# A change to a kernel

A Trainium2 kernel in Tile for eight cores. Each change is traced through the code before it is run; then its result is given, and at the end why.

## The inputs

From the reference program:

~~~python
kernel_name = 'mk_recurrent_d1_jaxref_r4_c70a21'
~~~

The reference program's inputs, by name, type and shape, before any split over the cores:

~~~text
L0_attn_x: bfloat16 [4, 1024, 256]
L0_attn_W_q: bfloat16 [256, 256]
L0_attn_W_k: bfloat16 [256, 256]
L0_attn_W_v: bfloat16 [256, 256]
L0_attn_W_o: bfloat16 [256, 256]
L0_ffn_wqkv: bfloat16 [2, 256, 1536]
L0_ffn_q_scale: bfloat16 [2, 64]
L0_ffn_k_scale: bfloat16 [2, 64]
L0_ffn_wo: bfloat16 [2, 512, 256]
L0_ffn_ln_g: bfloat16 [2, 256]
L0_ffn_ln_b: bfloat16 [2, 256]
L0_ffn_w1: bfloat16 [2, 256, 1364]
L0_ffn_b1: bfloat16 [2, 1364]
L0_ffn_w2: bfloat16 [2, 682, 256]
L0_ffn_b2: bfloat16 [2, 256]
~~~

## The kernel

This version passes the check below. Parts that the changes do not touch are left out, as marked.

~~~python
import contextlib
import ml_dtypes
import numpy as np
from concourse import bass, mybir
from concourse.kernels.custom_comms.operand import DstId, remote_transfer
from concourse.kernels.custom_comms.subchip_allgather import plan
from concourse.libnrt import TRN2_NUM_CORES_PER_NODE, PhysicalAddress, get_dma_mask_from_physical, logical_to_physical_core_id
BF = mybir.dt.bfloat16
F32 = mybir.dt.float32
AF = mybir.ActivationFunctionType
ALU = mybir.AluOpType
ENG = mybir.EngineType
GROUPS = [list(range(8))]
HID = 682
LN_EPS = 1e-5
DH = 64
SEGS = [[(1, 0, 2, 0), (3, 2, 2, 256)], [(0, 0, 1, 0), (2, 1, 2, 128), (4, 3, 1, 384)]]
def input_shard_spec():
    return {
        "L0_attn_x": (("core_a", "core_b"), None, None),
        "L0_attn_W_q": ("hbm", None),
        "L0_attn_W_k": ("hbm", None),
        "L0_attn_W_v": ("hbm", None),
    }
def _tables():
    half = np.arange(0, DH, 2, dtype=np.float64)
    inv = 1.0 / 10000.0 ** (half / DH)
    t = np.arange(-128, 512, dtype=np.float64)
    fr = t[:, None] * inv[None, :]
    base = (half + 0.4 * DH) / (1.4 * DH)
    sc = base[None, :] ** ((t[:, None] - 192.0) / 64.0)
    cos, sin = np.cos(fr), np.sin(fr)
    cols = [(cos * sc).T[:, 128:], (sin * sc).T[:, 128:], (cos / sc).T, (sin / sc).T]
    return np.concatenate(cols, 1).astype(ml_dtypes.bfloat16)
def _consts():
    out = np.zeros((128, 512), np.float32)
    p = np.arange(128)
    out[:, 0:128] = np.eye(128)
    out[:, 128:256] = np.eye(128) - 1.0 / 256.0
    out[:, 256:384] = np.where(p[None, :] > p[:, None], -1e30, 0.0)
    out[:, 384:512] = p[:, None] // 32 == p[None, :] // 32
    return out.astype(ml_dtypes.bfloat16)
def gather(tc, every, fin, blocks):
    NODE = TRN2_NUM_CORES_PER_NODE
    same = plan(2, 0) == plan(2, 1)
    with tc.collective(replica_groups=GROUPS, shared_outs=[every[:]], sems=4, alternate_barrier_sems=True) as cc:
        for b in blocks:
            for arm in tc.SwitchCoreId([ENG.Pool], n=NODE if same else 4 * NODE):
                node = arm.node_id_4 & 1
                first = arm.logical % NODE // 8 * 8
# ... lines 51 to 53 left out
                masks = [get_dma_mask_from_physical(c, cores[0]) for c in cores]
                cc.remote_dma_fused([remote_transfer(dst_ids=[DstId(rid=pa.rid, pnc=pa.pnc)], dma_engine_mask=masks[me], remote_sem=cc.sems[b].sem, src=fin[:, b, :], dst=every[:, b, me, :])])
                for n in range(4) if b == 3 and me == 0 else ():
                    cc.wait_inc(cc.sems[n], sum(m.bit_count() for m in masks), acquire=[every[:, n]])
def chunk(c):
    return (c * 128, 128 if c < 5 else 42)
def kernel(tc, ins, outs):
    nc = tc.nc
    sel_np = np.zeros((8, 128, 2), np.float32)
    sel_np[1::2, :, 0] = 1.0
    consts = (nc.inline_tensor(sel_np.reshape(8 * 128, 2), name="sel_tab"), nc.inline_tensor(_tables(), name="rot_tab"), nc.inline_tensor(_consts(), name="cst_tab"))
    pids = (nc.vector.partition_id(), nc.sync.partition_id())
    with tc.tile_pool(name="chk", bufs=1) as chk:
        unsafe = program(tc, ins, outs, consts, pids, chk)
        with tc.If(unsafe != 0):
            program(tc, ins, outs, consts, pids, None)
def program(tc, ins, outs, consts, pids, chk):
# ... lines 71 to 73 left out
    mmul = nc.tensor.matmul
    sel_d, tab_d, cst_d = consts
    pid_v, pid_s = pids
    exact = chk is None
    if not exact:
        rcs = chk.tile([128, 128], F32, name="rcs")
        rok = chk.tile([128, 128], F32, name="rok")
        cnt = chk.tile([128, 1], F32, name="cnt")
        cntb = chk.tile([128, 1], BF, name="cntb")
        cnts = chk.tile([128, 8, 1], BF, name="cnts")
        bad = chk.tile([1, 8], F32, name="bad")
        badi = chk.tile([1, 1], mybir.dt.int32, name="badi")
    with contextlib.ExitStack() as ctx:
        E = ctx.enter_context
        cst = E(tc.tile_pool(name="cst", bufs=1))
        wk = E(tc.tile_pool(name="wk", bufs=2))
        psS = E(tc.psum_pool(name="psS", bufs=3))
        psA = E(tc.psum_pool(name="psA", bufs=1))
        psM = E(tc.psum_pool(name="psM", bufs=1))
        E(tc.manual_schedule(engines={ENG.Activation, ENG.DVE, ENG.PE, ENG.Pool}))
        def mm():
            return psM.tile([128, 512], F32, name="mm", tag="mm")
        def mmb():
            return psM.tile([128, 1024], BF, name="mmb", tag="mm")
        def S2():
            return psS.tile([128, 2, 512], F32, name="S2", tag="S2")
        def S2b():
            return psS.tile([128, 2, 1024], BF, name="S2b", tag="S2")
        def rsqrt(dst, src, bias):
            nc.scalar.activation(dst, src, AF.Ln, bias=bias)
            nc.scalar.activation(dst, dst, AF.Exp, scale=-0.5)
        nc.scalar.preload_act_table_set("natural_log_exp_and_others")
        wsrc = cst.tile([128, 512], BF, name="wsrc")
        nc.gpsimd.memset(wsrc[:], 0.5)
        def pre(p, n):
            for _ in range(n):
                mmul(p, wsrc[:, 0:128], wsrc[:], start=True, stop=True)
        hv = pid_v % 2
        half = cst.tile([128, 1], BF, name="half")
        nc.vector.tensor_copy(half[:], wsrc[:, bass.ds(hv * 256, 1)])
        epsc = cst.tile([128, 1], F32, name="epsc")
        nc.gpsimd.memset(epsc[:], LN_EPS)
        tiny = cst.tile([128, 1], F32, name="tiny")
        nc.gpsimd.memset(tiny[:], 1e-30)
        xs = cst.tile([128, 8, 256], BF, name="xs")
# ... lines 119 to 121 left out
        cons = cst.tile([128, 512], BF, name="cons")
        nc.sync.dma_start(out=cons[:], in_=cst_d[:, :])
        ident, cen, negM, heads = cons[:, 0:128], cons[:, 128:256], cons[:, 256:384], cons[:, 384:512]
        wA = {}
        for n in ("q", "k", "v"):
            wA[n] = cst.tile([128, 256], BF, name="wA" + n)
            nc.scalar.dma_start(out=wA[n][:], in_=ins["L0_attn_W_" + n][:, :])
        wrot = [cst.tile([128, 2, 2, 2, 8, 32], BF, name=f"wrot{l}", tag="wrot") for l in range(2)]
        wqkv = [cst.tile([128, 2, 1536], BF, name=f"wqkv{l}", tag="wqkv") for l in range(2)]
        wo = [cst.tile([128, 4, 256], BF, name=f"wo{l}") for l in range(2)]
        w1 = [cst.tile([128, 2, 2 * HID], BF, name=f"w1{l}") for l in range(2)]
        w2 = [cst.tile([128, 6, 256], BF, name=f"w2{l}") for l in range(2)]
        rowt = cst.tile([33, 4 * 256 + 2 * HID], BF, name="rowt")
        rows = [rowt[0:1, :], rowt[32:33, :]]
        qks = [cst.tile([128, 128], BF, name=f"qks{l}") for l in range(2)]
        tab = cst.tile([128, 2304], BF, name="tab")
        tabq = [cst.tile([128, 2, 2, 512], BF, name=f"tabq{l}", tag="tabq") for l in range(2)]
        tabk = [cst.tile([128, 2, 2, 640], BF, name=f"tabk{l}", tag="tabk") for l in range(2)]
        woA = cst.tile([128, 2, 256], BF, name="woA")
        sel = cst.tile([128, 2], F32, name="sel")
        def load_qkv(l, eng):
            eng.dma_start(out=qks[l][:, 0:64], in_=ins["L0_ffn_q_scale"][l : l + 1, :].to_broadcast([128, 64]))
            eng.dma_start(out=qks[l][:, 64:128], in_=ins["L0_ffn_k_scale"][l : l + 1, :].to_broadcast([128, 64]))
            if l == 0:
                for i in range(4):
                    eng.dma_start(out=tab[32 * i : 32 * i + 32, :], in_=tab_d[:, :])
            eng.dma_start(out=wqkv[l][:], in_=ins["L0_ffn_wqkv"][l].rearrange("(k p) n -> p k n", p=128))
        def load_rest(l, eng):
            eng.dma_start(out=wo[l][:], in_=ins["L0_ffn_wo"][l].rearrange("(k p) n -> p k n", p=128))
            eng.dma_start(out=rows[l][:, 0:256], in_=ins["L0_ffn_ln_g"][l : l + 1, :])
            eng.dma_start(out=rows[l][:, 256:512], in_=ins["L0_ffn_ln_b"][l : l + 1, :])
            eng.dma_start(out=rows[l][:, 512:768], in_=ins["L0_ffn_b2"][l : l + 1, :])
            eng.dma_start(out=rows[l][:, 1024 : 1024 + 2 * HID], in_=ins["L0_ffn_b1"][l : l + 1, :])
            eng.dma_start(out=w1[l][:], in_=ins["L0_ffn_w1"][l].rearrange("(k p) n -> p k n", p=128))
            eng.dma_start(out=w2[l][:, 0:5, :], in_=ins["L0_ffn_w2"][l, 0:640].rearrange("(k p) n -> p k n", p=128))
            eng.dma_start(out=w2[l][0:42, 5, :], in_=ins["L0_ffn_w2"][l, 640:682])
# ... lines 158 to 163 left out
        WT = {n: cst.tile([128, 2, 2, 4, 32], BF, name="WT" + n) for n in ("q", "k")}
        for n in ("q", "k"):
            nc.gpsimd.memset(WT[n][:], 0.0)
        xnT = cst.tile([128, 2, 129 + 1024], BF, name="xnT")
        nc.gpsimd.memset(xnT[:, :, 0:129], 0.0)
        VA = cst.tile([128, 8, 8, 17], BF, name="VA")
        nc.gpsimd.memset(VA[:, :, :, 16:17], 1.0)
        ones = cst.tile([128, 64], BF, name="ones")
        nc.gpsimd.memset(ones[:], 1.0)
        zrow = cst.tile([33, 128], BF, name="zrow")
        nc.gpsimd.memset(zrow[:], 0.0)
        inv256 = cst.tile([128, 128], BF, name="inv256")
        nc.gpsimd.memset(inv256[:], 1.0 / 256.0)
        ncen = cst.tile([128, 128], BF, name="ncen")
        nc.gpsimd.memset(ncen[:], -1.0 / 256.0)
        WTv = cst.tile([128, 2, 128], BF, name="WTv")
        QT = cst.tile([128, 2, 1024], BF, name="QT")
        KT = cst.tile([128, 2, 1024], BF, name="KT")
        KM = cst.tile([128, 4, 2, 1024], BF, name="KM", tag="KM")
        for i in range(2):
            nc.gpsimd.memset(KM[:].bitcast(F32)[:, :, :, 256 * i : 256 * i + 256], 0.0)
        woT = cst.tile([128, 3, 256], BF, name="woT")
        oA = cst.tile([128, 8, 2, 4, 16], BF, name="oA")
        oP = cst.tile([128, 512], BF, name="oP")
        def k_apart(half):
            for j in range(4):
                r, t = slice(32 * j, 32 * j + 32), slice(512 * half, 512 * half + 512)
                nc.gpsimd.tensor_copy(KM[r, j, :, t], KT[r, :, t])
        def a_prep():
            pt = S2b()
            for i, n in enumerate(("k", "q", "v")):
                for k in range(2):
                    nc.tensor.transpose(pt[:, 0, 256 * i + 128 * k : 256 * i + 128 * k + 128], wA[n][:, 128 * k : 128 * k + 128], ident)
            for i, n in enumerate(("k", "q", "v")):
                for k in range(2):
                    v = pt[:, 0, 256 * i + 128 * k : 256 * i + 128 * k + 128]
                    if n == "v":
                        nc.scalar.copy(out=WTv[:, k, :], in_=v)
                    else:
                        nc.scalar.copy(out=WT[n][:, k, :, :, 0:16], in_=v.rearrange("p (g h d) -> p g h d", g=2, h=4))
        def a_qkv():
            half = 0
            tok = slice(129 + 512 * half, 129 + 512 * half + 512)
            for n, dst in (("k", KT), ("q", QT)):
                S = S2()
                for g in range(2):
                    for k in range(2):
                        mmul(S[:, g, :], WT[n][:, k, g].rearrange("p a b -> p (a b)"), xnT[:, k, tok], start=(k == 0), stop=(k == 1))
                nc.scalar.copy(out=dst[:, :, 512 * half : 512 * half + 512], in_=S[:])
                if n == "k":
                    k_apart(0)
            yield
            p = mm()
            for b in range(4):
                for k in range(2):
                    mmul(p[:, 128 * b : 128 * b + 128], xnT[:, k, 129 + 512 * half + 128 * b : 257 + 512 * half + 128 * b], WTv[:, k, :], start=(k == 0), stop=(k == 1))
            nc.scalar.copy(out=VA[:, 4 * half : 4 * half + 4, :, 0:16], in_=p[:].rearrange("p (n h d) -> p n h d", n=4, h=8))
        def a_qkv1():
            tok = slice(641, 1153)
            for n, dst in (("k", KT), ("q", QT)):
                for g in range(2):
                    p = psA.tile([128, 512], F32, name="kq", tag="acc")
                    for k in range(2):
                        mmul(p[:], WT[n][:, k, g].rearrange("p a b -> p (a b)"), xnT[:, k, tok], start=(k == 0), stop=(k == 1))
                    nc.scalar.copy(out=dst[:, g, 512:1024], in_=p[:])
                    if n == "k" and g == 1:
                        k_apart(1)
                    yield
            p = psA.tile([128, 512], F32, name="v", tag="acc")
            for b in range(4):
                for k in range(2):
                    mmul(p[:, 128 * b : 128 * b + 128], xnT[:, k, 641 + 128 * b : 769 + 128 * b], WTv[:, k, :], start=(k == 0), stop=(k == 1))
            nc.scalar.copy(out=VA[:, 4:8, :, 0:16], in_=p[:].rearrange("p (n h d) -> p n h d", n=4, h=8))
        def a_units(depth):
            pend = []
            def group(qh, g):
                acc, nk = [], 4 * qh + 4
                def pv(kb, hp, P):
                    if not acc:
                        acc.append(psA.tile([128, 4, 4, 17], F32, name="acc", tag="acc"))
                    for j in range(2):
                        jj = 2 * hp + j
                        for q in range(max(0, kb - 4 * qh), 4):
                            mmul(acc[0][:, q, jj, :], P[:, j, 128 * q : 128 * q + 128], VA[:, kb, 4 * g + jj, :], start=(kb == 0 and jj == 0 and q == 0), stop=(kb == nk - 1 and jj == 3 and q == 3))
                    if (kb, hp) == (nk - 1, 1):
                        u0 = 64 + 32 * qh + 16 * g
                        rc = wk.tile([128, 16], F32, name="rcA") if exact else rcs[:, u0 : u0 + 16]
                        rc = rc[:, 0:16].rearrange("p (a b) -> p a b", a=4)
                        nc.vector.reciprocal(rc.unsqueeze(3), acc[0][:, :, :, 16:17])
                        nc.vector.tensor_tensor(oA[:, 4 * qh : 4 * qh + 4, g], acc[0][:, :, :, 0:16], rc.unsqueeze(3).to_broadcast([128, 4, 4, 16]), op=ALU.mult)
                return pv
            for qh in range(2):
                for g in range(2):
                    nk = 4 * qh + 4
                    pv = group(qh, g)
                    if exact:
                        nmA = wk.tile([128, 4, 4], BF, name="nmA")
                        for q in range(4):
                            n = 128 * (4 * qh + q + 1)
                            for jj in range(4):
                                r = slice(32 * jj, 32 * jj + 32)
                                S = S2()
                                lhs = QT[r, g, 512 * qh + 128 * q : 512 * qh + 128 * q + 128]
                                for b in range((n + 511) // 512):
                                    w = min(512, n - 512 * b)
                                    last = n <= 512 * b + 512
                                    mmul(S[:, b, 0:w], lhs, KT[r, g, 512 * b : 512 * b + w], start=True, stop=not last)
                                    if last:
                                        mmul(S[:, b, w - 128 : w], ident, negM, start=False, stop=True)
                                mx = wk.tile([128, 1], F32, name="mx")
                                nc.vector.tensor_reduce(mx[:], S[:].rearrange("p a b -> p (a b)")[:, 0:n], axis=mybir.AxisListType.X, op=ALU.max)
                                nc.vector.tensor_scalar(nmA[:, q, jj : jj + 1], mx[:], -1.0, None, op0=ALU.mult)
                    for kb in range(nk):
                        q0 = max(0, (kb - 4 * qh) * 128)
                        for hp in range(2):
                            S = S2()
                            for j in range(2):
                                jj = 2 * hp + j
                                mmul(S[:, j, q0:512], KM[:, jj, g, 128 * kb : 128 * kb + 128], QT[:, g, 512 * qh + q0 : 512 * qh + 512], start=True, stop=not exact)
                                for q in range(q0 // 128, 4) if exact else ():
                                    mmul(S[:, j, 128 * q : 128 * q + 128], nmA[:, q, jj : jj + 1].to_broadcast([128, 128]), ident, start=False, stop=(q == 3))
                            P = wk.tile([128, 2, 512], BF, name="PA", bufs=depth + 2)
                            nc.scalar.activation(P[:, :, q0:512], S[:, :, q0:512], AF.Exp, scale=0.25)
                            if kb >= 4 * qh:
                                v = P[:, :, q0 : q0 + 128]
                                nc.gpsimd.affine_select(v, v, pattern=[[0, 2], [1, 128]], base=0, channel_multiplier=-1, compare_op=ALU.is_ge, fill=0.0)
                            pend.append((pv, kb, hp, P))
                            if len(pend) > depth:
                                f, *a = pend.pop(0)
                                f(*a)
                            yield
            for f, *a in pend:
                f(*a)
        mv8 = cst.tile([128, 8, 2], F32, name="mv8")
        nm8 = cst.tile([128, 8], F32, name="nm8")
        rs8 = cst.tile([128, 8], F32, name="rs8")
        xn8 = cst.tile([128, 8, 256], BF, name="xn8", tag="h")
        def ln_stats(i):
            st = wk.tile([128, 6], F32, name="st")
            nc.vector.bn_stats(st[:], xs[:, i, :])
            nc.vector.bn_aggr(mv8[:, i, :], st[:])
        def ln_rs(g):
            rs = rs8[:, 4 * g : 4 * g + 4]
            rsqrt(rs, mv8[:, 4 * g : 4 * g + 4, 1], epsc[:])
            nc.vector.scalar_tensor_tensor(nm8[:, 4 * g : 4 * g + 4], mv8[:, 4 * g : 4 * g + 4, 0], -1.0, rs, op0=ALU.mult, op1=ALU.mult)
        def ln_xn(i, act):
            if act:
                nc.scalar.activation(xn8[:, i, :], xs[:, i, :], AF.Identity, scale=rs8[:, i : i + 1], bias=nm8[:, i : i + 1])
            else:
                nc.vector.tensor_scalar(xn8[:, i, :], xs[:, i, :], mv8[:, i, 0:1], rs8[:, i : i + 1], op0=ALU.subtract, op1=ALU.mult)
        def ln_tr(g, act, n):
            pt = S2b()
            for i in range(4 * g, 4 * g + 4):
                for k in range(2):
                    c = 512 * k + 128 * (i - 4 * g)
                    nc.tensor.transpose(pt[:, 0, c : c + 128], xn8[:, i, k * 128 : k * 128 + 128], ident)
            o, v = xnT[:, :, 129 + g * 512 : 641 + g * 512], pt[:, 0, :].rearrange("p (k t) -> p k t", k=2)
            if act:
                nc.scalar.copy(out=o, in_=v)
            else:
                nc.vector.tensor_copy(o, v)
            pre(S2()[:, 0, :], n)
        qc = [cst.tile([128, 4], F32, name=f"qc{l}") for l in range(2)]
        gb = [cst.tile([128, 6], F32, name=f"gb{l}") for l in range(2)]
        b1c = [cst.tile([128, 12], F32, name=f"b1c{l}") for l in range(2)]
        def prep_rot(l):
            wv = wqkv[l][:, :, 0:1024].rearrange("p k (i h s d) -> p k i h s d", i=2, h=8, s=2)
            for r in range(2):
                for k in range(2):
                    nc.gpsimd.tensor_copy(wrot[l][:, k, :, r], wv[:, k, :, :, r])
        def prep_scales(l):
            pc = mm()
            for i in range(4):
                for j in range(4):
                    mmul(pc[32 * j : 32 * j + 32, i : i + 1], qks[l][0:1, 32 * i : 32 * i + 32], ones[0:1, 0:1], start=True, stop=True, tile_position=(0, 32 * j))
            nc.vector.tensor_copy(qc[l][:], pc[:, 0:4])
            for i, t in enumerate((tabq[l], tabk[l])):
                n = 512 + 128 * i
                for cs in range(2):
                    for r in range(2):
                        nc.vector.tensor_scalar(t[:, cs, r, :], tab[:, 1024 * i + n * cs : 1024 * i + n * cs + n], qc[l][:, 2 * i + r : 2 * i + r + 1], None, op0=ALU.mult)
        def prep_ffn(l):
            o1 = ones[32 * l : 32 * l + 1, 0:1]
            S = S2()
# ... lines 348 to 352 left out
            lnb = wk.tile([128, 2], BF, name="lnb")
# ... lines 354 to 363 left out
        def pair_exchange(recv, send):
            NODE = TRN2_NUM_CORES_PER_NODE
            same = plan(2, 0) == plan(2, 1)
            with tc.collective(replica_groups=GROUPS, shared_outs=[recv], sems=1, alternate_barrier_sems=True) as cc:
                for arm in tc.SwitchCoreId([ENG.Pool], n=NODE if same else 4 * NODE):
                    me = arm.logical % NODE
                    peer = logical_to_physical_core_id(me ^ 1, arm.node_id_4 & 1, trn_type="TRN2")
                    mask = get_dma_mask_from_physical(arm.pa.phys, peer)
                    pa = PhysicalAddress.from_phys(peer)
                    cc.remote_dma_fused([remote_transfer(dst_ids=[DstId(rid=pa.rid, pnc=pa.pnc)], dma_engine_mask=mask, remote_sem=cc.sems[0].sem, src=send(me % 2), dst=recv)])
                cc.wait_inc(cc.sems[0], 16, acquire=[recv])
        class Unit:
            def __init__(self, l, xin, qkT, i, G, n_pre=0):
# ... lines 377 to 380 left out
                self.tt = wk.tile([128, 2, 2, 512], BF, name="tt", bufs=2)
                self.sq = wk.tile([128, 2, 512], BF, name="sq", bufs=2)
                self.sb = wk.tile([128, 2, 512], BF, name="sb", bufs=3)
                self.S = S2()
                pre(self.S[:, 0, :], n_pre)
                for g, k in ((G, 0), (G, 1)) if own else ((0, 0), (0, 1), (1, 0), (1, 1)):
                    for r in range(2):
                        o = self.S[:, r, :] if own else self.S[:, r, 128 * g : 128 * g + 128]
                        w = wrot[l][:, k, i, r, 4 * g : 4 * g + 4].rearrange("p h d -> p (h d)")
                        mmul(o, w, xin[:, k, 129 - k : 641 - k] if own else xin[:, k, 1 - k : 129 - k], start=(k == 0), stop=(k == 1))
            def copy(self):
                nc.scalar.copy(out=self.sb[:, :, 0 : self.n], in_=self.S[:, :, 0 : self.n])
            def squares(self):
                b = self.sb[:, :, 0 : self.n]
                nc.vector.tensor_tensor(self.sq[:, :, 0 : self.n], b, b, op=ALU.mult)
            def products(self):
                if self.own:
                    t = tabk[self.l][:, :, :, 128:640] if self.i else tabq[self.l][:]
                    nc.vector.tensor_tensor(self.tt[:], self.sb[:].unsqueeze(1).to_broadcast([128, 2, 2, 512]), t, op=ALU.mult)
                    return
                b = self.sb[:, :, 0:256].rearrange("p r (c t) -> p r c t", c=2)
                for cs in range(2):
                    o = self.tt[:, cs, :, 0:256].rearrange("p r (c t) -> p r c t", c=2)
                    nc.vector.tensor_tensor(o, b, tabk[self.l][:, cs, :, 0:128].unsqueeze(2).to_broadcast([128, 2, 2, 128]), op=ALU.mult)
            def adds(self, eng):
                v = lambda cs, r: self.tt[:, cs, r, 0 : self.n] if self.own else self.tt[:, cs, r, 0 : self.n].rearrange("p (c t) -> p c t", c=2)
                o = lambda r: self.q[:, r] if self.own else self.q[:, :, r]
                eng.tensor_tensor(o(0), v(0, 0), v(1, 1), op=ALU.subtract)
                eng.tensor_tensor(o(1), v(0, 1), v(1, 0), op=ALU.add)
            def sums(self):
                self.ps = mm()
                for r in range(2):
                    mmul(self.ps[:, 0 : self.n], heads, self.sq[:, r, 0 : self.n], start=(r == 0), stop=(r == 1))
            def inv(self):
                self.ri = wk.tile([128, 512], F32, name="ri", bufs=3)
                ln = wk.tile([128, 512], F32, name="lnr", bufs=1)
                nc.scalar.activation(ln[:, 0 : self.n], self.ps[:, 0 : self.n], AF.Ln, bias=tiny[:])
                nc.scalar.activation(self.ri[:, 0 : self.n], ln[:, 0 : self.n], AF.Exp, scale=-0.5)
            def scale(self):
                w = self.n if self.own else 128
                for g in range(self.n // w):
                    q = self.q if self.own else self.q[:, g]
                    ri = self.ri[:, w * g : w * g + w].unsqueeze(1).to_broadcast([128, 2, w])
                    nc.vector.scalar_tensor_tensor(q, ri, 1e12, q, op0=ALU.min, op1=ALU.mult)
        def b_v(l, xin, vt, b, n, copy, n_pre=0):
            S = S2()
            pre(S[:, 0, :], n_pre)
            for i in range(n):
                c0 = (b + i) * 128 + 1
                for k in range(2):
                    mmul(S[:, i, :], xin[:, k, c0 - k : c0 - k + 128], wqkv[l][:, k, 1024:1536], start=(k == 0), stop=(k == 1))
            copy(vt[:, b : b + n, :, 0:64], S[:, 0:n].rearrange("p n (a b) -> p n a b", a=8))
        if exact:
            nmB = cst.tile([128, 8, 5, 1], BF, name="nmB")
            hal = cst.tile([128, 1], BF, name="hal")
            nc.vector.tensor_scalar(hal[:], sel[:, 0:1], 1.0, 1e30, op0=ALU.subtract, op1=ALU.mult)
        def b_max(qkT, G):
            for j in range(4):
                p = slice(32 * j, 32 * j + 32)
                S = S2()
                for w in range(4):
                    o = S[:, w // 2, 256 * (w % 2) : 256 * (w % 2) + 256]
                    for r in range(2):
                        mmul(o, qkT[p, 0, G, r, 128 + 128 * w : 256 + 128 * w], qkT[p, 1, G, r, 128 * w : 128 * w + 256], start=(r == 0 and w % 2 == 0), stop=False, tile_position=(32 * j, 0))
                    if w == 0:
                        mmul(o[:, 0:128], ident, hal[:].to_broadcast([128, 128]), start=False, stop=False)
                    mmul(o[:, 0:128], negM, ident, start=False, stop=False)
                    mmul(o[:, 128:256], ident, negM, start=False, stop=(w % 2 == 1))
                mx = wk.tile([128, 4], F32, name="mxB")
                nc.vector.tensor_reduce(mx[:].rearrange("p (a b) -> p a b", a=2), S[:].rearrange("p a (b c) -> p a b c", b=2), axis=mybir.AxisListType.X, op=ALU.max)
                nc.vector.tensor_scalar(nmB[:, 4 * G + j, 0:4, 0], mx[:], -1.0, None, op0=ALU.mult)
                nc.vector.tensor_tensor(nmB[:, 4 * G + j, 4], nmB[:, 4 * G + j, 0], hal[:], op=ALU.add)
        def b_score(qkT, G, t, n):
            if exact and t == 0:
                b_max(qkT, G)
            S = [S2(), S2()]
            pre(S[0][:, 0, :], n)
            for kb, w, n, c in SEGS[t]:
                for r in range(2):
                    for j in range(4):
                        p = slice(32 * j, 32 * j + 32)
                        mmul(S[j // 2][:, j % 2, c : c + 128 * n], qkT[p, 1, G, r, kb * 128 : kb * 128 + 128], qkT[p, 0, G, r, 128 + w * 128 : 128 + (w + n) * 128], start=(c == 0 and r == 0), stop=False, tile_position=(32 * j, 0))
            Ps = []
            for a in range(2):
                for j in range(2):
                    for i in range(4) if exact else ():
                        m = nmB[:, 4 * G + 2 * a + j, 4 if t == 1 and i == 0 else i]
                        mmul(S[a][:, j, 128 * i : 128 * i + 128], m.to_broadcast([128, 128]), ident, start=False, stop=False)
                    mmul(S[a][:, j, :].rearrange("p (a b) -> p a b", a=4)[:, t::2, :], negM, ident.unsqueeze(1).to_broadcast([128, 2, 128]), start=False, stop=True)
                P = wk.tile([128, 2, 4, 128], BF, name="P", bufs=6)
                nc.scalar.activation(P[:].rearrange("p a b c -> p a (b c)"), S[a][:], AF.Exp, scale=8.0)
                v = P[:, :, 1 - t :: 2, :]
                nc.gpsimd.affine_select(v, v, pattern=[[0, 2], [0, 2], [-1, 128]], base=0, channel_multiplier=1, compare_op=ALU.is_ge, fill=0.0)
                Ps.append(P)
            return Ps
        def b_pv(l, vt, hp, Ps):
            oN = wk.tile([128, 4, 2, 64], BF, name="oN", bufs=3)
            num = S2()
            for j in range(2):
                nv = num[:, j, 0:260].rearrange("p (w d) -> p w d", w=4)
                for t in range(2):
                    for kb, w, n, c in SEGS[t]:
                        for i in range(n):
                            mmul(nv[:, w + i, :], Ps[t][:, j, c // 128 + i, :], vt[:, kb, 2 * hp + j, :], start=(t == 0 and c + i == 0), stop=(t == 1 and c + 128 * i == 384))
            nv = num[:, :, 0:260].rearrange("p j (w d) -> p j w d", w=4)
            u0 = 32 * l + 8 * hp
            rc = wk.tile([128, 8], F32, name="rc") if exact else rcs[:, u0 : u0 + 8]
            rc = rc[:, 0:8].rearrange("p (a b) -> p a b", a=2)
            nc.vector.reciprocal(rc.unsqueeze(3), nv[:, :, :, 64:65])
            nc.vector.tensor_tensor(oN[:].rearrange("p w j d -> p j w d"), nv[:, :, :, 0:64], rc.unsqueeze(3).to_broadcast([128, 2, 4, 64]), op=ALU.mult)
            return oN
        def b_tr(oT, hp, oN):
            pt = mmb()
            for w in range(4):
                nc.tensor.transpose(pt[:, 128 * w : 128 * w + 128], oN[:, w].rearrange("p a b -> p (a b)"), ident)
            nc.vector.tensor_copy(oT[:, hp, :], pt[:, 0:512])
        def b_layer(l, xin, x1, qkT, vt, oT, fill, side):
            nc.gpsimd.tensor_copy(vt[:, 1:5, :, 64:65], ones[:, 0:32].rearrange("p (a b c) -> p a b c", a=4, b=8))
            nc.gpsimd.tensor_copy(vt[:, 0, :, 64:65], sel[:, 0:1].unsqueeze(1).to_broadcast([128, 8, 1]))
            U = lambda i, G, n=0: Unit(l, xin, qkT, i, G, n)
            Ps, oN = {}, {}
            def score(G, t, k):
                for a, P in enumerate(b_score(qkT, G, t, k)):
                    Ps.setdefault(2 * G + a, []).append(P)
            def work(u, eng=None):
                u.products()
                u.adds(eng or nc.vector)
            if l == 1:
                b_v(l, xin, vt, 3, 2, nc.vector.tensor_copy, 5)
            q0 = U(0, 0, 4 if l == 0 else 0)
            q0.copy()
            q0.squares()
            fill(1)
            k0 = U(1, 0)
            next(side, None)
            q0.sums()
            work(q0)
            k0.copy()
            q0.inv()
            k0.squares()
            h = U(1, 2)
            next(side, None)
            k0.sums()
            work(k0)
            h.copy()
            k0.inv()
            q0.scale()
            h.squares()
            q1 = U(0, 1)
            next(side, None)
            h.sums()
            work(h)
            q1.copy()
            h.inv()
            k0.scale()
            q1.squares()
            fill(1)
            next(side, None)
            k1 = U(1, 1)
            q1.sums()
            work(q1)
            h.scale()
            k1.copy()
            q1.inv()
            k1.squares()
            score(0, 0, 0)
            b_v(l, xin, vt, 1, 2, nc.scalar.copy)
            next(side, None)
            k1.sums()
            work(k1)
            q1.scale()
            k1.inv()
            fill(1)
            k1.scale()
            next(side, None)
            fill(1)
            if l == 0:
                b_v(l, xin, vt, 3, 2, nc.vector.tensor_copy)
            score(0, 1, 0)
            fill(1)
            b_v(l, xin, vt, 0, 1, nc.scalar.copy)
            fill(4)
            oN[0] = b_pv(l, vt, 0, Ps[0])
            score(1, 0, 0)
            fill(4)
            if l == 0:
                prep_scales(1)
            oN[1] = b_pv(l, vt, 1, Ps[1])
            b_tr(oT, 0, oN[0])
            score(1, 1, 0)
            fill(4)
            b_tr(oT, 1, oN[1])
            fill(2)
            oN[2] = b_pv(l, vt, 2, Ps[2])
            fill(1)
            oN[3] = b_pv(l, vt, 3, Ps[3])
            b_tr(oT, 2, oN[2])
            fill(1)
            S = S2()
            for hp in range(4):
                if hp == 2:
                    b_tr(oT, 3, oN[3])
                for dc in (1, 0):
                    mmul(S[:, dc, :], wo[l][:, hp, dc * 128 : dc * 128 + 128], oT[:, hp, :], start=(hp == 0), stop=(hp == 3))
            for dc in (1, 0):
                nc.vector.tensor_tensor(x1[:, dc, 1:513], S[:, dc, :], xin[:, dc, 129:641], op=ALU.add)
        def edge(x1, ev):
            pair_exchange(ev[:], lambda h: x1[:, 1, 511:513])
            nc.vector.tensor_scalar(x1[:, 1, 0:1], ev[:, 1:2], sel[:, 0:1], None, op0=ALU.mult)
        def b_ln(l, x1, side):
            prep = prep_ffn(l)
            h = cst.tile([128, 2, 512], BF, name="h", tag="h")
            xc = S2()
            for k in range(2):
                for c in range(2):
                    mmul(xc[:, c, :], cen if k == c else ncen[:], x1[:, k, 1 - k : 513 - k], start=(k == 0), stop=(k == 1))
            next(prep)
            sq = wk.tile([128, 2, 512], BF, name="lsq", tag="sq", bufs=2)
            for c in range(2):
                nc.scalar.activation(sq[:, c], xc[:, c], AF.Square)
            next(side, None)
            v = mm()
            for c in range(2):
                mmul(v[:], inv256[:], sq[:, c], start=(c == 0), stop=(c == 1))
            rstd = wk.tile([128, 512], F32, name="rstd", tag="lnr", bufs=1)
            rsqrt(rstd[:], v[:], epsc[:])
            next(prep, None)
            next(side, None)
            if l == 0:
                pre(S2()[:, 0, :], 4)
            for c in range(2):
                nc.vector.scalar_tensor_tensor(h[:, c], xc[:, c], gb[l][:, c : c + 1], rstd[:], op0=ALU.mult, op1=ALU.mult)
            next(side, None)
            return h
        def b_ffn(l, h, down):
            hid = cst.tile([128, 6, 512], BF, name="hid", tag="hid")
            nc.scalar.preload_act_table_set("gelu_and_others")
            for c in range(6):
                s, w = chunk(c)
                S = S2()
                for part in (1, 0):
                    for k in range(2):
                        mmul(S[0:w, part, :], w1[l][:, k, part * HID + s : part * HID + s + w], h[:, k, :], start=(k == 0), stop=(k == 1))
                g = wk.tile([128, 512], BF, name="g")
                nc.scalar.activation(g[0:w, :], S[0:w, 1, :], AF.Gelu, bias=b1c[l][0:w, 6 + c : 7 + c])
                nc.vector.scalar_tensor_tensor(hid[0:w, c, :], S[0:w, 0, :], b1c[l][0:w, c : c + 1], g[0:w, :], op0=ALU.add, op1=ALU.mult)
                if c > 1:
                    down(hid, c - 2)
            down(hid, 4)
            down(hid, 5)
        ua = a_units(3)
        def fill(n):
            for _ in range(n):
                next(ua, None)
        xB = cst.tile([128, 2, 641], BF, name="xB")
        x1a = cst.tile([128, 2, 513], BF, name="x1a")
        x1b = cst.tile([128, 2, 513], BF, name="x1b")
        x2 = cst.tile([128, 2, 641], BF, name="x2")
        ev = [cst.tile([128, 2], BF, name=f"ev{l}") for l in range(2)]
        hr = cst.tile([128, 2, 129], BF, name="hr")
        hm = cst.tile([128, 2, 129], BF, name="hm")
        def attn_tiles(l):
            return (cst.tile([128, 2, 2, 2, 640], BF, name=f"qkT{l}", tag="qkT"), cst.tile([128, 5, 8, 65], BF, name=f"vt{l}", tag="vt"),
                    cst.tile([128, 4, 512], BF, name=f"oT{l}", tag="oT"))
        pre(S2()[:, 0, :], 8)
        for i in range(4):
            ln_stats(i)
        ln_rs(0)
        a_prep()
        pre(S2()[:, 0, :], 8)
        ln_stats(4)
        for i in range(4):
# ... lines 653 to 657 left out
        for i in range(4, 8):
            ln_xn(i, i % 2)
        qkv0, qkv1 = a_qkv(), a_qkv1()
        next(qkv0)
        ln_tr(1, False, 0)
        next(qkv0, None)
        nc.vector.tensor_copy(xB[:], xnT[:, :, bass.ds(hv * 512, 641)])
        prep_rot(0)
        prep_scales(0)
        qkT, vt, oT = attn_tiles(0)
        b_layer(0, xB, x1a, qkT, vt, oT, fill, qkv1)
        edge(x1a, ev[0])
        fill(2)
        prep_rot(1)
        xo = cst.tile([128, 4, 256], BF, name="xo")
        wsel = cst.tile([128, 2, 256], BF, name="wsel")
        def side0():
            nc.vector.tensor_copy(xo[:], xs[:, bass.ds(hv * 4, 4), :])
            pt = mmb()
            for e in range(2):
                for k in range(2):
                    nc.tensor.transpose(pt[:, 256 * k + 128 * e : 256 * k + 128 * e + 128], woA[:, e, 128 * k : 128 * k + 128], ident)
            nc.vector.tensor_copy(woT[:, 0:2, :], pt[:, 0:512].rearrange("p (k d) -> p k d", k=2))
            yield
            yield
            nc.vector.tensor_copy(woT[:, 2, :], woT[:, 0, :])
            nc.vector.tensor_copy(wsel[:], woT[:, bass.ds(hv, 2), :])
        h = b_ln(0, x1a, side0())
        dn = []
        def down0(hid, c):
            if c == 0:
                dn.append(S2())
            s, w = chunk(c)
            for dc in range(2):
                mmul(dn[0][:, dc, :], w2[0][0:w, c, dc * 128 : dc * 128 + 128], hid[0:w, c, :], start=(c == 0), stop=(c == 5))
        b_ffn(0, h, down0)
        nc.scalar.preload_act_table_set("natural_log_exp_and_others")
        res = lambda o, a, b: [nc.vector.scalar_tensor_tensor(o[:, dc], dn[0][:, dc, a:b], gb[0][:, 4 + dc : 5 + dc], x1a[:, dc, 1 + a : 1 + b], op0=ALU.add, op1=ALU.add) for dc in range(2)]
        res(hm[:], 383, 512)
        pair_exchange(hr[:].rearrange("p a b -> p (a b)"), lambda h: hm[:].rearrange("p a b -> p (a b)"))
        res(x2[:, :, 129:641], 0, 512)
        nc.vector.tensor_scalar(x2[:, :, 0:129], hr[:], sel[:, 0:1], None, op0=ALU.mult)
        qkT, vt, oT = attn_tiles(1)
        b_layer(1, x2, x1b, qkT, vt, oT, fill, iter(()))
        edge(x1b, ev[1])
        fill(48)
        oAf = oA[:].rearrange("p n g h d -> p (n g h d)")
        pair_exchange(oP[:], lambda h: oAf[:, 512 * (1 - h) : 1024 - 512 * h])
        every = cst.tile([128, 4, 8, 256], BF, name="every", tag="KM")
        if not exact:
            nc.gpsimd.memset(every[:].bitcast(F32), 0.0)
        fin = cst.tile([128, 4, 256], BF, name="fin")
        ov = out.rearrange("b (h n p) d -> p n (b h) d", h=2, n=4, p=128)
        oO = cst.tile([128, 512], BF, name="oO")
        sA = cst.tile([128, 2, 512], BF, name="sA")
        oS = cst.tile([128, 2, 512], BF, name="oS")
        def side1():
            nc.vector.tensor_copy(oO[:], oAf[:, bass.ds(hv * 512, 512)])
            pt = psA.tile([128, 2, 512], BF, name="oT", tag="acc")
            def tr(e, src):
                for b in range(4):
                    nc.tensor.transpose(pt[:, e, 128 * b : 128 * b + 128], src[:, 128 * b : 128 * b + 128], ident)
                nc.vector.tensor_copy(oS[:, e], pt[:, e])
            tr(0, oO)
            yield
            tr(1, oP)
            S = S2()
            for b in range(4):
                for e in range(2):
                    mmul(S[:, b // 2, 256 * (b % 2) : 256 * (b % 2) + 256], oS[:, e, 128 * b : 128 * b + 128], wsel[:, e, :], start=(e == 0), stop=(e == 1))
            yield
            for i in range(2):
                nc.vector.tensor_scalar(sA[:, i], S[:, i, :], 0.5, None, op0=ALU.mult)
        h = b_ln(1, x1b, side1())
        if not exact:
            nc.vector.tensor_scalar(rok[:], rcs[:], 1e-26, None, op0=ALU.is_ge)
            nc.vector.scalar_tensor_tensor(rok[:], rcs[:], 1e17, rok[:], op0=ALU.is_le, op1=ALU.mult)
            nc.vector.tensor_reduce(cnt[:], rok[:], axis=mybir.AxisListType.X, op=ALU.add)
            nc.vector.tensor_copy(cntb[:], cnt[:])
            with tc.collective(replica_groups=GROUPS, shared_outs=[cnts[:]], sems=1) as cc:
                cc.remote_dma_broadcast_einops(cnts[:], cntb[:], remote_sem=cc.sems[0], repeat="R p f -> S p R f")
                cc.wait_inc(cc.sems[0], 16, acquire=[cnts[:]])
        yt = []
        yt.append(S2())
        for b in range(4):
            y = yt[0][:, b // 2, 256 * (b % 2) : 256 * (b % 2) + 256]
            mmul(y, ones[32:33, 0:1].to_broadcast([1, 128]), rows[1][:, 512:768], start=(b % 2 == 0), stop=False)
            for k in range(2):
                mmul(y[:, 128 * k : 128 * k + 128], x1b[:, k, 1 + 128 * b : 129 + 128 * b], ident, start=False, stop=False)
        def down1(hid, c):
            if c == 3 and not exact:
                pt = mm()
                mmul(pt[0:1, 0:8], ones[:, 0:1], cnts[:].rearrange("p a b -> p (a b)"), start=True, stop=True)
                nc.vector.tensor_scalar(bad[:], pt[0:1, 0:8], float(128 * 128), None, op0=ALU.not_equal)
                with nc.allow_low_precision("counts of at most 8"):
                    nc.vector.tensor_reduce(badi[:], bad[:], axis=mybir.AxisListType.X, op=ALU.add)
            s, w = chunk(c)
            for b in range(4):
                y = yt[0][:, b // 2, 256 * (b % 2) : 256 * (b % 2) + 256]
                mmul(y, hid[0:w, c, 128 * b : 128 * b + 128], w2[1][0:w, c, :], start=False, stop=(c == 5 and b % 2 == 1))
        b_ffn(1, h, down1)
        def blocks():
            for b in (0, 2, 1, 3):
                d = slice(256 * (b % 2), 256 * (b % 2) + 256)
                y = yt[0][:, b // 2, d]
                th = wk.tile([128, 256], F32, name="th")
                nc.scalar.activation(th[:], y, AF.Tanh, scale=0.5)
                gg = wk.tile([128, 256], BF, name="gg")
                nc.vector.scalar_tensor_tensor(gg[:], th[:], 1.0, y, op0=ALU.add, op1=ALU.mult)
                nc.vector.tensor_tensor(gg[:], gg[:], sA[:, b // 2, d], op=ALU.mult)
                nc.vector.tensor_tensor(fin[:, b, :], gg[:], xo[:, b, :], op=ALU.add)
                yield b
        if exact:
            with tc.collective(replica_groups=GROUPS, shared_outs=[every[:]], sems=4) as cc:
                for b in blocks():
                    cc.remote_dma_broadcast_einops(every[:, b], fin[:, b, :], remote_sem=cc.sems[b], repeat="R p f -> S p R f")
                for b in range(4):
                    cc.wait_inc(cc.sems[b], 16, acquire=[every[:, b]])
                    (nc.sync if b % 2 else nc.scalar).dma_start(out=ov[:, b], in_=every[:, b])
            return None
        gather(tc, every, fin, blocks())
        for i, b in enumerate((0, 2, 1, 3)):
            (nc.sync if i % 2 else nc.scalar).dma_start(out=ov[:, b], in_=every[:, b])
        return nc.values_load(badi[:], min_val=0, max_val=8)
~~~

## The check

Each version is built for the chip and then run in the instruction-level simulator with its race detector on. The run must end, and the outputs must be finite and agree with the reference within bounds. A version can fail by a data race, a semaphore race, a deadlock, NaN or inf, wrong values, a read of memory that it has not written, or a refusal by the build. The simulator fills memory that was never written with NaN and refuses most reads of bytes that still belong to an earlier tile. Tile gives a tile its slot at its first write; tiles of one tag take their slots in the order in which the code first writes them, while other ready work may be reordered; a deadlock over slots is found when the kernel is built. The race detector takes semaphore waits and drains, with what follows from them, as order. Queue order serves between TensorE's matmuls and transposes, except in the row-tile case below; on another engine it does not order a compute instruction's write after an earlier compute instruction's read, whatever the distance. It also counts as data races, when nothing orders them, two engines on one PSUM bank and 32-partition quadrant, reads included; two matmuls from different row tiles of one tiling mode into one bank and quadrant; and two Pool instructions in which different Q7 cores both read or both write the same 16 partitions, the cores being counted from each operand's start partition. A wait on an engine's compute instruction covers its earlier compute instructions. Most reads of SBUF or PSUM bytes last written under another tensor's name are refused, padding included.

## Change 1, to the kernel above

~~~diff
--- before.py
+++ after.py
@@ -14,6 +14,7 @@
 HID = 682
 LN_EPS = 1e-5
 DH = 64
+FILLS = [[0, 2, 2, 1, 1, 1, 4, 4, 4, 2, 2, 1], [1, 1, 1, 1, 1, 0, 3, 3, 3, 1, 1, 1]]
 SEGS = [[(1, 0, 2, 0), (3, 2, 2, 256)], [(0, 0, 1, 0), (2, 1, 2, 128), (4, 3, 1, 384)]]
 def input_shard_spec():
     return {
@@ -221,19 +222,19 @@
         def a_qkv1():
             tok = slice(641, 1153)
             for n, dst in (("k", KT), ("q", QT)):
+                S = S2()
                 for g in range(2):
-                    p = psA.tile([128, 512], F32, name="kq", tag="acc")
                     for k in range(2):
-                        mmul(p[:], WT[n][:, k, g].rearrange("p a b -> p (a b)"), xnT[:, k, tok], start=(k == 0), stop=(k == 1))
-                    nc.scalar.copy(out=dst[:, g, 512:1024], in_=p[:])
-                    if n == "k" and g == 1:
-                        k_apart(1)
-                    yield
-            p = psA.tile([128, 512], F32, name="v", tag="acc")
+                        mmul(S[:, g, :], WT[n][:, k, g].rearrange("p a b -> p (a b)"), xnT[:, k, tok], start=(k == 0), stop=(k == 1))
+                nc.scalar.copy(out=dst[:, :, 512:1024], in_=S[:])
+                if n == "k":
+                    k_apart(1)
+                yield
+            p = S2()[:, 0, :]
             for b in range(4):
                 for k in range(2):
                     mmul(p[:, 128 * b : 128 * b + 128], xnT[:, k, 641 + 128 * b : 769 + 128 * b], WTv[:, k, :], start=(k == 0), stop=(k == 1))
-            nc.scalar.copy(out=VA[:, 4:8, :, 0:16], in_=p[:].rearrange("p (n h d) -> p n h d", n=4, h=8))
+            nc.scalar.copy(out=VA[:, 4:8, :, 0:16], in_=p.rearrange("p (n h d) -> p n h d", n=4, h=8))
         def a_units(depth):
             pend = []
             def group(qh, g):
@@ -494,7 +495,7 @@
             for w in range(4):
                 nc.tensor.transpose(pt[:, 128 * w : 128 * w + 128], oN[:, w].rearrange("p a b -> p (a b)"), ident)
             nc.vector.tensor_copy(oT[:, hp, :], pt[:, 0:512])
-        def b_layer(l, xin, x1, qkT, vt, oT, fill, side):
+        def b_layer(l, xin, x1, qkT, vt, oT, fills, side):
             nc.gpsimd.tensor_copy(vt[:, 1:5, :, 64:65], ones[:, 0:32].rearrange("p (a b c) -> p a b c", a=4, b=8))
             nc.gpsimd.tensor_copy(vt[:, 0, :, 64:65], sel[:, 0:1].unsqueeze(1).to_broadcast([128, 8, 1]))
             U = lambda i, G, n=0: Unit(l, xin, qkT, i, G, n)
@@ -505,12 +506,14 @@
             def work(u, eng=None):
                 u.products()
                 u.adds(eng or nc.vector)
+            def step():
+                fill(next(fills))
             if l == 1:
-                b_v(l, xin, vt, 3, 2, nc.vector.tensor_copy, 5)
-            q0 = U(0, 0, 4 if l == 0 else 0)
+                b_v(l, xin, vt, 3, 2, nc.vector.tensor_copy)
+            q0 = U(0, 0)
             q0.copy()
             q0.squares()
-            fill(1)
+            step()
             k0 = U(1, 0)
             next(side, None)
             q0.sums()
@@ -526,6 +529,7 @@
             k0.inv()
             q0.scale()
             h.squares()
+            step()
             q1 = U(0, 1)
             next(side, None)
             h.sums()
@@ -534,7 +538,7 @@
             h.inv()
             k0.scale()
             q1.squares()
-            fill(1)
+            step()
             next(side, None)
             k1 = U(1, 1)
             q1.sums()
@@ -550,32 +554,32 @@
             work(k1)
             q1.scale()
             k1.inv()
-            fill(1)
+            step()
             k1.scale()
             next(side, None)
-            fill(1)
+            step()
             if l == 0:
                 b_v(l, xin, vt, 3, 2, nc.vector.tensor_copy)
             score(0, 1, 0)
-            fill(1)
+            step()
             b_v(l, xin, vt, 0, 1, nc.scalar.copy)
-            fill(4)
+            step()
             oN[0] = b_pv(l, vt, 0, Ps[0])
             score(1, 0, 0)
-            fill(4)
+            step()
             if l == 0:
                 prep_scales(1)
             oN[1] = b_pv(l, vt, 1, Ps[1])
             b_tr(oT, 0, oN[0])
             score(1, 1, 0)
-            fill(4)
+            step()
             b_tr(oT, 1, oN[1])
-            fill(2)
+            step()
             oN[2] = b_pv(l, vt, 2, Ps[2])
-            fill(1)
+            step()
             oN[3] = b_pv(l, vt, 3, Ps[3])
             b_tr(oT, 2, oN[2])
-            fill(1)
+            step()
             S = S2()
             for hp in range(4):
                 if hp == 2:
@@ -594,6 +598,7 @@
             for k in range(2):
                 for c in range(2):
                     mmul(xc[:, c, :], cen if k == c else ncen[:], x1[:, k, 1 - k : 513 - k], start=(k == 0), stop=(k == 1))
+            next(side, None)
             next(prep)
             sq = wk.tile([128, 2, 512], BF, name="lsq", tag="sq", bufs=2)
             for c in range(2):
@@ -665,13 +670,14 @@
         prep_rot(0)
         prep_scales(0)
         qkT, vt, oT = attn_tiles(0)
-        b_layer(0, xB, x1a, qkT, vt, oT, fill, qkv1)
+        b_layer(0, xB, x1a, qkT, vt, oT, iter(FILLS[0]), qkv1)
         edge(x1a, ev[0])
-        fill(2)
+        fill(3)
         prep_rot(1)
         xo = cst.tile([128, 4, 256], BF, name="xo")
         wsel = cst.tile([128, 2, 256], BF, name="wsel")
         def side0():
+            yield
             nc.vector.tensor_copy(xo[:], xs[:, bass.ds(hv * 4, 4), :])
             pt = mmb()
             for e in range(2):
@@ -692,42 +698,50 @@
                 mmul(dn[0][:, dc, :], w2[0][0:w, c, dc * 128 : dc * 128 + 128], hid[0:w, c, :], start=(c == 0), stop=(c == 5))
         b_ffn(0, h, down0)
         nc.scalar.preload_act_table_set("natural_log_exp_and_others")
+        fill(2)
         res = lambda o, a, b: [nc.vector.scalar_tensor_tensor(o[:, dc], dn[0][:, dc, a:b], gb[0][:, 4 + dc : 5 + dc], x1a[:, dc, 1 + a : 1 + b], op0=ALU.add, op1=ALU.add) for dc in range(2)]
         res(hm[:], 383, 512)
         pair_exchange(hr[:].rearrange("p a b -> p (a b)"), lambda h: hm[:].rearrange("p a b -> p (a b)"))
         res(x2[:, :, 129:641], 0, 512)
         nc.vector.tensor_scalar(x2[:, :, 0:129], hr[:], sel[:, 0:1], None, op0=ALU.mult)
+        fill(2)
         qkT, vt, oT = attn_tiles(1)
-        b_layer(1, x2, x1b, qkT, vt, oT, fill, iter(()))
+        b_layer(1, x2, x1b, qkT, vt, oT, iter(FILLS[1]), iter(()))
         edge(x1b, ev[1])
-        fill(48)
         oAf = oA[:].rearrange("p n g h d -> p (n g h d)")
-        pair_exchange(oP[:], lambda h: oAf[:, 512 * (1 - h) : 1024 - 512 * h])
         every = cst.tile([128, 4, 8, 256], BF, name="every", tag="KM")
-        if not exact:
-            nc.gpsimd.memset(every[:].bitcast(F32), 0.0)
         fin = cst.tile([128, 4, 256], BF, name="fin")
         ov = out.rearrange("b (h n p) d -> p n (b h) d", h=2, n=4, p=128)
         oO = cst.tile([128, 512], BF, name="oO")
         sA = cst.tile([128, 2, 512], BF, name="sA")
         oS = cst.tile([128, 2, 512], BF, name="oS")
+        yt = []
         def side1():
+            fill(48)
+            pair_exchange(oP[:], lambda h: oAf[:, 512 * (1 - h) : 1024 - 512 * h])
+            if not exact:
+                nc.gpsimd.memset(every[:].bitcast(F32), 0.0)
             nc.vector.tensor_copy(oO[:], oAf[:, bass.ds(hv * 512, 512)])
+            yield
+            yt.append(S2())
+            for b in range(4):
+                y = yt[0][:, b // 2, 256 * (b % 2) : 256 * (b % 2) + 256]
+                mmul(y, ones[32:33, 0:1].to_broadcast([1, 128]), rows[1][:, 512:768], start=(b % 2 == 0), stop=False)
+                for k in range(2):
+                    mmul(y[:, 128 * k : 128 * k + 128], x1b[:, k, 1 + 128 * b : 129 + 128 * b], ident, start=False, stop=False)
+            yield
             pt = psA.tile([128, 2, 512], BF, name="oT", tag="acc")
-            def tr(e, src):
+            for e, src in enumerate((oO, oP)):
                 for b in range(4):
                     nc.tensor.transpose(pt[:, e, 128 * b : 128 * b + 128], src[:, 128 * b : 128 * b + 128], ident)
                 nc.vector.tensor_copy(oS[:, e], pt[:, e])
-            tr(0, oO)
-            yield
-            tr(1, oP)
-            S = S2()
+            S = [mm(), psA.tile([128, 512], F32, name="sA", tag="acc")]
             for b in range(4):
                 for e in range(2):
-                    mmul(S[:, b // 2, 256 * (b % 2) : 256 * (b % 2) + 256], oS[:, e, 128 * b : 128 * b + 128], wsel[:, e, :], start=(e == 0), stop=(e == 1))
+                    mmul(S[b // 2][:, 256 * (b % 2) : 256 * (b % 2) + 256], oS[:, e, 128 * b : 128 * b + 128], wsel[:, e, :], start=(e == 0), stop=(e == 1))
             yield
             for i in range(2):
-                nc.vector.tensor_scalar(sA[:, i], S[:, i, :], 0.5, None, op0=ALU.mult)
+                nc.vector.tensor_scalar(sA[:, i], S[i][:], 0.5, None, op0=ALU.mult)
         h = b_ln(1, x1b, side1())
         if not exact:
             nc.vector.tensor_scalar(rok[:], rcs[:], 1e-26, None, op0=ALU.is_ge)
@@ -737,13 +751,6 @@
             with tc.collective(replica_groups=GROUPS, shared_outs=[cnts[:]], sems=1) as cc:
                 cc.remote_dma_broadcast_einops(cnts[:], cntb[:], remote_sem=cc.sems[0], repeat="R p f -> S p R f")
                 cc.wait_inc(cc.sems[0], 16, acquire=[cnts[:]])
-        yt = []
-        yt.append(S2())
-        for b in range(4):
-            y = yt[0][:, b // 2, 256 * (b % 2) : 256 * (b % 2) + 256]
-            mmul(y, ones[32:33, 0:1].to_broadcast([1, 128]), rows[1][:, 512:768], start=(b % 2 == 0), stop=False)
-            for k in range(2):
-                mmul(y[:, 128 * k : 128 * k + 128], x1b[:, k, 1 + 128 * b : 129 + 128 * b], ident, start=False, stop=False)
         def down1(hid, c):
             if c == 3 and not exact:
                 pt = mm()
~~~

### Trace

1. Hunks in order.
 - `FILLS`: two Python lists, one per layer.
 - `a_qkv1`: PSUM moves from `psA` tag `acc` to `S2()`. The K and Q copies become one copy per tensor over `dst[:, :, 512:1024]`. There are now two yields instead of four.
 - `b_layer`: `fill(n)` becomes `step()`, reading an iterator; warm-up `pre` matmuls are dropped; one new step after `h.squares()`.
 - `b_ln`: one more `next(side, None)`, after the `xc` matmuls.
 - Main body: `fill(3)`, two new `fill(2)`; `side0` gets a leading `yield`.
 - `side1`: takes over `fill(48)`, the `oP` exchange, the `every` memset and the `yt` seed. Its product goes to `mm()` and a `psA` tile instead of an S2 tile.

2. Can `next(fills)` run dry? The steps follow q0.squares, h.squares, q1.squares, k1.inv, k1.scale, score(0,1), b_v(0), score(1,0), score(1,1), b_tr 1, b_pv 2 and b_tr 2, which is twelve. Both lists hold twelve entries. `fill` is a free name in `b_layer`, found in `program`, where `def fill(n)` runs before the first call. No StopIteration arises.

3. How many units run, and where? `a_units` yields 2·4·2 = 16 times for qh=0 and 2·8·2 = 32 times for qh=1, 48 in all. FILLS[0] sums to 24; with `fill(3)` 27, and with the two `fill(2)` 31. FILLS[1] sums to 17, giving 48. After `b_layer(1)` the generator therefore stands at its 48th yield with three pv calls in `pend`. `fill(48)` in `side1` flushes those and then gets None. All of `oA` is written before the exchange names `oAf`.

4. Does a qh=1 unit read KT, QT or VA too early? `qkv1` is advanced after `k0=U`, after `h=U` and after `q1=U`: K, then Q, then V. By then only the 2 units of the second step have been emitted, all with qh=0. Unit 17 comes with the eighth step or so (0+2+2+1+1+1+4 = 11 through the seventh, 15 through the eighth, 19 through the ninth). So KM's second half from `k_apart(1)`, and `VA[:, 4:8]`, are written in program order before their readers.

5. Shapes in `a_qkv1`: `S[:, g, :]` is 512 fp32, one bank per matmul. The copy reads both banks, fully written by g=0 and g=1, into `dst[:, :, 512:1024]`, 2×512 per partition. For V, `p = S2()[:, 0, :]` uses bank 0 only; the four 128-column blocks cover it, and only that bank is read. Each start clears the bank's bits, but the earlier block has already finished its two matmuls, and the Trainium skill's PSUM page says that only bits are cleared, not data. Values hold.

6. Could three S2 slots deadlock in layer 0? `Unit.S` is held from `U()` to `copy()`. Between `k0=U` and `k0.copy()` the side takes one S2, read by its own ACT copy at once: two slots. The same holds for h and q1. The new step after `h.squares()` comes when `h.copy()` has been emitted and `q1` has not started, so no unit tile is held. `score` takes two slots, both released by its own Exp instructions. PSUM is 6+1+1 banks, unchanged.

7. `fill(2)` before `res(hm[:], ...)`: `dn[0]` holds one slot, leaving two for units, whose tiles are released by their own Exp. The table set was restored to `natural_log_exp_and_others` on the line before, so Exp is available. The second `fill(2)` holds no S2 at all. In `PA`, three pending tiles plus the current one fit in depth+2 = 5.

8. Tag `acc`: units hold an accumulator from the fourth unit to the end of a group, also across `b_ln(0)` and the layer boundary. Who else uses `psA` then? `a_qkv1` used to; now only `side1` does, after `fill(48)` has emitted the last group's reciprocal and multiply. No wait points backward.

9. Count of `next(side)` in `b_ln`: after `xc`, after the squares, after the second `next(prep, None)`, after `h`: four. `side0` gives empty, xo/woT, empty, woT[2]/wsel. `side1` gives flush/exchange/memset/oO, yt, transposes and product, `sA`. All segments run; `wsel` and `sA` are written before their readers.

10. S2 in `b_ln(1)`: `xc` holds one. The first side segment flushes pv only, which takes no S2. `prep_ffn` takes `S = S2()`; its remaining lines are partly left out. Then `yt` takes the third slot and keeps it to the end. `xc` is released by the two `scalar_tensor_tensor` into `h`, before `b_ffn`, which then has two slots. The printed tiles fit.

11. Tag `mm` in `b_ln(1)`: `v = mm()` is read by `rsqrt`'s Ln before side segment three takes `S[0] = mm()`. It is read into `sA` in segment four, before `down1` takes `pt = mm()`. In `psA`, "oT" is 2·512·2 = 2048 bytes, one bank. "sA" is first written at b=2, after both `oS` copies have been emitted. The `oS` reads need those copies anyway. Both halves are fully written, so `S[i][:]` reads no foreign bytes.

12. `yt` seed: operands are `ones[32:33]`, `rows[1][:, 512:768]`, `x1b` and `ident`. `x1b[:, dc, 1:513]` is written at the end of `b_layer(1)` and not changed afterwards. b=0 starts bank 0; b=1 has start=False and overwrites where the bits are clear. No other start reaches these banks until `down1`, since the transposes and `sA` product go to psM and psA. The K=1 matmul at row 32 and the full-height matmuls are not different row tiles of one tiling mode.

13. Collective order on Pool: edge, `oP` exchange, counts, final gather, the same sequence and alternation. Could cores wait in a ring? The `oP` send needs the flush on PE, which follows `xc` matmuls needing `x1b[:, 1, 0:1]`, which needs the peer's `ev`, sent before that peer's own flush. The chain goes forward only.

14. `every` shares the KM slot. The memset is emitted after `fill(48)`, and every KM read belongs to the 48 units emitted earlier, so the slot's release has all its accessors behind it. The memset still precedes the counts collective and `gather`, whose inner lines are partly left out. In the exact path, `every` is first written by the later collective.

15. Weighing: no printed line reads before a write, and no held slot blocks its own release. The riskiest new access is `side1`'s `S = [mm(), psA.tile(...)]`, taking two single-buffer tags. `rsqrt(rstd[:], v[:], epsc[:])` and the flush in `fill(48)` close it. The forecast is a pass, with residual doubt on the unprinted part of `prep_ffn`.

Verdict before the run: it passes the check (chance of passing: 85 in 100).

### Result

The version passed the check.

## Why change 1 passed

A near version deadlocked:

~~~text
concourse.bass_interp.DeadlockException: Deadlock detected!
Tile wqkv1_150 (needed by I-194, InstDMACopy from kernel.py::149) is waiting for a slot of tag 'wqkv' of pool 'cst' (bufs=1); all of that tag's slots are held by wqkv0_149.
Tile kq_520 (needed by I-521, InstMatmult from kernel.py::228) is waiting for a slot of tag 'acc' of pool 'psA' (bufs=1); all of that tag's slots are held by acc_511.
If the tiles on a line above must be live at the same time, raise bufs= for their tag or give some of them another tag.
Core 0, ins I-522, InstMatmult from kernel.py::228 deadlocked waiting for instruction I-521, InstMatmult from kernel.py::228 to start in instruction I-522
[cut]
~~~

From that version to this one:

~~~diff
--- before.py
+++ after.py
@@ -223,17 +223,17 @@
             tok = slice(641, 1153)
             for n, dst in (("k", KT), ("q", QT)):
+                S = S2()
                 for g in range(2):
-                    p = psA.tile([128, 512], F32, name="kq", tag="acc")
                     for k in range(2):
-                        mmul(p[:], WT[n][:, k, g].rearrange("p a b -> p (a b)"), xnT[:, k, tok], start=(k == 0), stop=(k == 1))
-                    nc.scalar.copy(out=dst[:, g, 512:1024], in_=p[:])
-                    if n == "k" and g == 1:
-                        k_apart(1)
-                    yield
-            p = psA.tile([128, 512], F32, name="v", tag="acc")
+                        mmul(S[:, g, :], WT[n][:, k, g].rearrange("p a b -> p (a b)"), xnT[:, k, tok], start=(k == 0), stop=(k == 1))
+                nc.scalar.copy(out=dst[:, :, 512:1024], in_=S[:])
+                if n == "k":
+                    k_apart(1)
+                yield
+            p = S2()[:, 0, :]
             for b in range(4):
                 for k in range(2):
                     mmul(p[:, 128 * b : 128 * b + 128], xnT[:, k, 641 + 128 * b : 769 + 128 * b], WTv[:, k, :], start=(k == 0), stop=(k == 1))
-            nc.scalar.copy(out=VA[:, 4:8, :, 0:16], in_=p[:].rearrange("p (n h d) -> p n h d", n=4, h=8))
+            nc.scalar.copy(out=VA[:, 4:8, :, 0:16], in_=p.rearrange("p (n h d) -> p n h d", n=4, h=8))
         def a_units(depth):
             pend = []
~~~

The place most likely to break is `a_qkv1`, because `psA` has one slot for tag `acc` and the units use it too. With `a_units(3)` the first `pv`, and so the first `acc` tile, comes when the fourth unit is emitted. `FILLS[0]` begins 0, 2, 2, so the step after `q1.squares()` emits units three and four. The fourth `next(side, None)` follows it.

In the near version `a_qkv1` has four yields, so that fourth call is the second Q half. Its `p = psA.tile(..., name="kq", tag="acc")` needs the slot that `acc_511` holds, which is what the message names. That accumulator is freed only after the eighth unit's `pv`, emitted with unit eleven, later in TensorE's manual order. The `wqkv1` line is likely a consequence: layer 1's load waits for layer 0's readers.

Here `S = S2()` and `p = S2()[:, 0, :]` take other slots, freed by their own ScalarE copies. Two yields also finish K, Q and V by the third call. The older kernel had emitted two units before its fourth call and took V at the fifth, before unit three. The rule, a tag's slots go in the written order of first writes, is Tile's, as the check states and the message shows.

On a chip. No chip run of this version is shown, and a pass in the simulator leaves that open.

The trace in hindsight. The forecast was right. Step 8 decided it: it saw that units hold `acc` from the fourth unit and that `a_qkv1` no longer uses it. It did not work out that the old tiles would have met the new fills.

Step 4 is false in "Unit 17 comes with the eighth step or so": the running count is 15 after the eighth step and 19 after the ninth, so it comes in the ninth. Its conclusion stands, since V is already emitted with two units.

The other counts hold: twelve steps, 24 + 3 + 4 + 17 = 48 units, four side calls. Step 10 rested in part on `prep_ffn`, partly left out, and step 11's use of `mm` also depends on it; the pass settles both for the build and simulator.

To carry over. When interleaved work is moved earlier, find the unit that first takes each single-slot PSUM tag, and check that no other user of the tag is written between that unit and the accumulator's release.
